# A change to a kernel

A Trainium2 kernel in Tile. Each change is traced through the code before it is run; then its result is given, and at the end why.

## The inputs

The reference program's inputs, by name, type and shape:

~~~text
x: float32 [16, 256, 28, 28]
L0_conv_centroids1: float32 [256, 16, 9]
L0_conv_wsub1: float32 [256, 9, 256]
L0_conv_bn1_gamma: float32 [256]
L0_conv_bn1_beta: float32 [256]
L0_conv_bn1_mean: float32 [256]
L0_conv_bn1_var: float32 [256]
L0_conv_centroids2: float32 [256, 16, 9]
L0_conv_wsub2: float32 [256, 9, 256]
L0_conv_bn2_gamma: float32 [256]
L0_conv_bn2_beta: float32 [256]
L0_conv_bn2_mean: float32 [256]
L0_conv_bn2_var: float32 [256]
L0_conv_se_w1: float32 [256, 16]
L0_conv_se_b1: float32 [16]
L0_conv_se_w2: float32 [16, 256]
L0_conv_se_b2: float32 [256]
~~~

## The kernel

This version passes the check below.

~~~python
from contextlib import ExitStack
import concourse.bass as bass
import concourse.tile as tile
from concourse import mybir
from concourse.masks import make_block_diagonal
from concourse._compat import with_exitstack
F32 = mybir.dt.float32
AF = mybir.ActivationFunctionType
ALU = mybir.AluOpType
AX = mybir.AxisListType
PSUM = bass.MemoryType.PSUM
DRAM = bass.MemoryType.DRAM
P = 128
H = W = 28
HW = H * W
NPAD = (H + 2) * W
K = 16
NCH = 3
NRT = 88
NT = NRT // 4
NG = NT // 2
CPAD = NRT * NCH
GN_EPS = 1e-5
BN_EPS = 1e-5
PROW = [(v, 8) for v in range(7)] + [(24, 1), (27, 1)]
ONE = 30
MROW = (7, 15, 23)
NROW = [r for r in range(32) if r % 8 != 7][:27]
PXT = ((0, 384, 0, 384), (384, 400, 368, 416))
UNITS = ((0, 2), (2, 2), (4, 2), (6, 2), (8, 2), (10, 1))
def prow(j, s):
    base, step = PROW[j * 3 + s % 3]
    return base + step * (s // 3)
@with_exitstack
def kernel_body(
    ctx: ExitStack,
    tc: tile.TileContext,
    x: bass.AP,
    wd1: bass.AP,
    cw1: bass.AP,
    ws1: bass.AP,
    wd2: bass.AP,
    cw2: bass.AP,
    ws2: bass.AP,
    nhalf: bass.AP,
    mones: bass.AP,
    vec: bass.AP,
    se_w1: bass.AP,
    se_b1: bass.AP,
    se_w2: bass.AP,
    out: bass.AP,
):
    nc = tc.nc
    B, C, _ = x.shape
    NB = C // P
    RED = se_w1.shape[1]
    const = ctx.enter_context(tc.tile_pool(name="const", bufs=1))
    dram = ctx.enter_context(tc.tile_pool(name="dram", bufs=1, space=DRAM))
    drot = ctx.enter_context(tc.tile_pool(name="drot", bufs=3, space=DRAM))
    small = ctx.enter_context(tc.tile_pool(name="small", bufs=3))
    p_acc = ctx.enter_context(tc.tile_pool(name="p_acc", bufs=1, space=PSUM))
    p_ring = ctx.enter_context(tc.tile_pool(name="p_ring", bufs=6, space=PSUM))
    gmat = const.tile([P, P], F32, name="gmat")
    make_block_diagonal(nc, gmat, 8)
    ctx.enter_context(tc.manual_schedule())
    def bank(name):
        return p_ring.tile([P, 512], F32, tag="ps", name=name)
    def view(t, off, dims):
        return bass.AP(t.tensor, t.offset + off, [list(d) for d in dims])
    DX = CPAD * NPAD
    d_home = [dram.tile([3 * CPAD, NPAD], F32, name=f"home{i}") for i in range(2)]
    d_pat = [dram.tile([NRT * 32, HW], F32, name=f"pat{i}") for i in range(3)]
    d_zero = dram.tile([2, NPAD], F32, name="zero")
    nc.scalar.preload_act_table_set("natural_log_exp_and_others")
    xpool = ctx.enter_context(tc.tile_pool(name="xpool", bufs=2))
    def load_x(b):
        t = xpool.tile([P, NB, HW], F32, tag="xt", name="xt")
        nc.gpsimd.dma_start(t, x[b].rearrange("(b p) n -> p b n", p=P))
        xs[b] = t
    xs = {}
    load_x(0)
    def zeros(dims):
        return view(d_zero, 0, dims)
    def clear_home(i):
        t = d_home[i]
        nc.scalar.dma_start(view(t, 0, [[NPAD, 3 * CPAD], [29 * W, 2], [1, W]]), zeros([[0, 3 * CPAD], [0, 2], [1, W]]))
        nc.scalar.dma_start(view(t, C * NPAD, [[DX, 3], [NPAD, CPAD - C], [1, NPAD]]), zeros([[0, 3], [0, CPAD - C], [1, NPAD]]))
    def clear_pat(i):
        t = d_pat[i]
        nc.scalar.dma_start(view(t, 7 * HW, [[32 * HW, NRT], [8 * HW, 4], [1, HW]]), zeros([[0, NRT], [0, 4], [1, HW]]))
        nc.scalar.dma_start(view(t, ONE * HW, [[32 * HW, NRT], [1, HW]]), view(d_zero, NPAD, [[0, NRT], [1, HW]]))
    with tc.tile_pool(name="zo", bufs=1) as zpool:
        zo = zpool.tile([2, NPAD], F32, name="zo")
        nc.vector.memset(zo, 1.0)
        nc.vector.memset(zo[0:1], 0.0)
        nc.scalar.dma_start(d_zero, zo)
    clear_home(0)
    clear_pat(0)
    nc.vector.tensor_scalar_mul(gmat, gmat, 1.0 / 8.0)
    mhalf = const.tile([P, NB], F32, name="mhalf")
    nc.vector.memset(mhalf, -0.5)
    def load(ap, name):
        t = const.tile(list(ap.shape), F32, name=name)
        nc.sync.dma_start(t, ap)
        return t
    vecs = load(vec, "vecs")
    nhalf_sb = load(nhalf, "nhalf_sb")
    mones_sb = load(mones, "mones_sb")
    wd = [load(wd1, "wd0")]
    cw = [load(cw1, "cw0")]
    ws = [load(ws1, "ws0")]
    wd.append(load(wd2, "wd1"))
    cw.append(load(cw2, "cw1"))
    ws.append(load(ws2, "ws1"))
    w1_sb = const.tile([P, NB, RED], F32, name="w1_sb")
    nc.sync.dma_start(w1_sb, se_w1.rearrange("(b p) r -> p b r", p=P))
    w2_sb = load(se_w2, "w2_sb")
    b1_sb = const.tile([RED, 1], F32, name="b1_sb")
    nc.sync.dma_start(b1_sb, se_b1.rearrange("(p o) -> p o", o=1))
    nb2_sb = const.tile([P, NB], F32, name="nb2_sb")
    nc.vector.tensor_scalar_mul(nb2_sb, vecs[:, :, 8], -1.0)
    def rsqrt(dst, src, eps, n):
        t = small.tile([P, n], F32, name="rs_t")
        nc.gpsimd.tensor_scalar(t, src, eps, None, op0=ALU.add)
        nc.gpsimd.tensor_tensor(dst, t, mhalf[:, :n], ALU.pow)
    bn = []
    for l in range(2):
        ga, be, mu, va = (vecs[:, :, 4 * l + i] for i in range(4))
        sc = const.tile([P, NB], F32, name=f"bnsc{l}")
        sh = const.tile([P, NB], F32, name=f"bnsh{l}")
        rsqrt(sc, va, BN_EPS, NB)
        nc.vector.tensor_mul(sc, sc, ga)
        nc.vector.tensor_mul(sh, mu, sc)
        nc.vector.tensor_sub(sh, be, sh)
        bn.append((sc, sh))
    def setup_codes(l):
        wf = wd[l].rearrange("p t m -> p (t m)")
        n = NT * 64
        for c0 in range(0, n, 416):
            m = min(416, n - c0)
            sq = tpool.tile([P, 416], F32, tag="z", name="sq")
            nc.gpsimd.tensor_tensor(sq[:, :m], wf[:, c0 : c0 + m], wf[:, c0 : c0 + m], ALU.mult)
            ps = bank("sqp")
            nc.tensor.matmul(ps[:, :m], lhsT=nhalf_sb, rhs=sq[:, :m], start=True, stop=True)
            nc.vector.tensor_add(wf[:, c0 : c0 + m], wf[:, c0 : c0 + m], ps[:, :m])
        nc.vector.tensor_add(wd[l], wd[l], mones_sb.unsqueeze(1).to_broadcast([P, NT, 64]))
    hpool = ctx.enter_context(tc.tile_pool(name="hpool", bufs=1))
    ppool = ctx.enter_context(tc.tile_pool(name="ppool", bufs=5))
    tpool = ctx.enter_context(tc.tile_pool(name="tpool", bufs=4))
    epool = ctx.enter_context(tc.tile_pool(name="epool", bufs=6))
    npool = ctx.enter_context(tc.tile_pool(name="npool", bufs=4))
    rpool = ctx.enter_context(tc.tile_pool(name="rpool", bufs=2))
    mxs = [const.tile([P, 8, 32], F32, name=f"mx{i}") for i in range(2)]
    for t in mxs:
        nc.vector.memset(t, 0.0)
    sides = {dx: const.tile([P, NB, HW], F32, name=f"side{dx}") for dx in (0, 2)}
    for t in sides.values():
        nc.gpsimd.memset(t, 0.0)
    gst = {}
    nrm = {}
    def gn_stats(b):
        st = small.tile([P, NB, 2, 6], F32, name="gn_st")
        mv = small.tile([P, NB, 2], F32, name="gn_mv")
        for k in range(NB):
            for i in range(2):
                nc.vector.bn_stats(st[:, k, i, :], xs[b][:, k, i * (HW // 2) : (i + 1) * (HW // 2)])
            nc.vector.bn_aggr(mv[:, k, :], st[:, k])
        gst[b] = mv
    def gn_mean(b):
        mv = gst[b]
        ps = bank("gnp")[:, : 2 * NB]
        nc.tensor.matmul(ps, lhsT=gmat, rhs=mv.rearrange("p b t -> p (b t)"), start=True, stop=True)
        gm = small.tile([P, NB, 2], F32, name="gn_gm", bufs=6)
        nc.vector.tensor_copy(gm.rearrange("p b t -> p (b t)"), ps)
        dv = small.tile([P, NB], F32, name="gn_dv")
        nc.vector.tensor_sub(dv, mv[:, :, 0], gm[:, :, 0])
        nc.vector.tensor_mul(dv, dv, dv)
        gst[b] = gm, dv
    def gn_var(b):
        gm, dv = gst.pop(b)
        ps = bank("gnp")[:, :NB]
        nc.tensor.matmul(ps, lhsT=gmat, rhs=dv, start=True, stop=True)
        var = small.tile([P, NB], F32, name="gn_var")
        nc.vector.tensor_add(var, gm[:, :, 1], ps)
        rstd = small.tile([P, NB], F32, name="gn_rstd", bufs=6)
        rsqrt(rstd, var, GN_EPS, NB)
        nrm[b] = gm, rstd
    homes = {}
    def gn_apply(b):
        gm, rstd = nrm[b]
        xt = xs.pop(b)
        for k in range(NB):
            nc.gpsimd.tensor_scalar(
                xt[:, k], xt[:, k], gm[:, k, 0:1], rstd[:, k : k + 1], op0=ALU.subtract, op1=ALU.mult
            )
        homes[0, b] = xt
    def pat_of(l, b):
        if l == 0:
            return d_pat[2 if b == 1 else 0]
        return d_pat[0 if b == B - 1 else 1]
    def shift(l, b, dx, k):
        img = homes[l, b][:, k].rearrange("p (r w) -> p r w", w=W)
        to = sides[dx][:, k].rearrange("p (r w) -> p r w", w=W)
        if dx == 0:
            nc.gpsimd.tensor_copy(to[:, :, 1:W], img[:, :, 0 : W - 1])
        else:
            nc.gpsimd.tensor_copy(to[:, :, 0 : W - 1], img[:, :, 1:W])
    def to_home(l, b, dx):
        src = homes[l, b] if dx == 1 else sides[dx]
        nc.gpsimd.dma_start(view(d_home[l], dx * DX + W, [[NPAD, P], [P * NPAD, NB], [1, HW]]), src)
    def to_pat(l, b, n):
        dx, j = (1, 0, 2)[n // 3], n % 3
        base, step = PROW[j * 3 + dx]
        nc.gpsimd.dma_start(
            view(pat_of(l, b), base * HW, [[32 * HW, NRT], [step * HW, 3], [1, HW]]),
            view(d_home[l], dx * DX + j * NPAD, [[3 * NPAD, NRT], [W, 3], [1, HW]]),
        )
    ys = {}
    se = {}
    def se_hidden(b):
        _, ysum = ys[b]
        ps = bank("sep")[:, :1]
        n = 0
        for k in range(NB):
            for i in range(2):
                nc.tensor.matmul(
                    ps[0:RED], lhsT=w1_sb[:, k, :], rhs=ysum[:, k, i : i + 1],
                    start=(n == 0), stop=(n == 2 * NB - 1),
                )
                n += 1
        hid = small.tile([RED, 1], F32, name="se_hid")
        nc.scalar.activation(hid, ps[0:RED], AF.Relu, bias=b1_sb, scale=1.0 / HW)
        se[b] = hid
    def se_gate(b):
        hid = se[b]
        ps = bank("sep")[:, :NB]
        for k in range(NB):
            nc.tensor.matmul(
                ps[:, k : k + 1], lhsT=w2_sb[:, k * P : (k + 1) * P], rhs=hid, start=True, stop=True
            )
        gt = small.tile([P, NB], F32, name="se_gt")
        for k in range(NB):
            nc.scalar.activation(
                gt[:, k : k + 1], ps[:, k : k + 1], AF.Exp, bias=nb2_sb[:, k : k + 1], scale=-1.0
            )
        nc.vector.tensor_scalar_add(gt, gt, 1.0)
        nc.vector.reciprocal(gt, gt)
        gm, rstd = nrm[b]
        nb = small.tile([P, NB], F32, name="se_nb")
        nc.vector.tensor_mul(nb, gm[:, :, 0], rstd)
        nc.vector.tensor_scalar_mul(nb, nb, -1.0)
        se[b] = gt, nb
    def finish(b, k):
        gt, nb = se[b]
        y, _ = ys[b]
        _, rstd = nrm[b]
        xt = xs[b]
        nc.scalar.activation(y[:, k], y[:, k], AF.Identity, bias=nb[:, k : k + 1], scale=gt[:, k : k + 1])
        nc.vector.scalar_tensor_tensor(y[:, k], xt[:, k], rstd[:, k : k + 1], y[:, k], op0=ALU.mult, op1=ALU.add)
        nc.vector.scalar_tensor_tensor(y[:, k], y[:, k], 0.0, xt[:, k], op0=ALU.max, op1=ALU.add)
    def store(b):
        nc.gpsimd.dma_start(out[b].rearrange("(b p) n -> p b n", p=P), ys.pop(b)[0])
        for d in (se, nrm, xs):
            d.pop(b)
    def patches(u):
        g0, ng = u["span"]
        px, n, wpx, wn = u["px"]
        pt = ppool.tile([P, 4, 416], F32, tag="pt", name="pt")
        nc.gpsimd.dma_start(
            pt[:, : 2 * ng, :wn],
            view(pat_of(u["l"], u["b"]), 2 * g0 * P * HW + wpx, [[HW, P], [P * HW, 2 * ng], [1, wn]]),
        )
        u["pt"] = pt
        u["mx"] = mxs[u["n"] % 2]
    def logits(u, gi, first, rows, n):
        l, g = u["l"], u["span"][0] + gi
        bs = [bank("lg") for _ in range(4)]
        for i in range(4):
            for h in range(2):
                nc.tensor.matmul(
                    bs[i][64 * h : 64 * h + 64, :n],
                    lhsT=wd[l][32 * i : 32 * i + rows, 2 * g + h, :],
                    rhs=u["pt"][32 * i : 32 * i + rows, 2 * gi + h, first : first + n],
                    start=True, stop=True,
                )
        return bs
    def a_logits(u, gi):
        u["lg", gi] = logits(u, gi, 0, 31, u["px"][3])
    def a_turn(u, gi):
        n = u["px"][3]
        zs = []
        for i in range(4):
            z = tpool.tile([P, 416], F32, tag="z", name="z")
            nc.vector.transpose(z[:, :n], u["lg", gi][i][:, :n])
            zs.append(z)
        u["z", gi] = zs
        del u["lg", gi]
    def a_max(u, gi):
        n = u["px"][3]
        for i, z in enumerate(u.pop(("z", gi))):
            nc.vector.tensor_reduce(
                u["mx"][:, 4 * gi + i].rearrange("p (c b) -> p b c", c=2)[:, : n // 32],
                z[:, :n].rearrange("p (b c k) -> p b c k", c=2, k=K),
                axis=AX.X, op=ALU.max,
            )
    def m_turn(u):
        ng = u["span"][1]
        mt = small.tile([P, 8, 32], F32, name="mt")
        nc.vector.transpose(
            mt[:, : 4 * ng].rearrange("p a b -> p (a b)"), u["mx"][:, : 4 * ng].rearrange("p a b -> p (a b)")
        )
        u["mt"] = mt
    def m_out(u):
        ng = u["span"][1]
        d = drot.tile([2 * 8 * 64, 32], F32, tag="dm", name="dm")
        for h in range(2):
            nc.sync.dma_start(
                view(d, h * 16384, [[32, 64], [2048, 4 * ng], [1, 32]]), u["mt"][64 * h : 64 * h + 64, : 4 * ng]
            )
        u["dm"] = d
    def m_in(u):
        px, n, wpx, _ = u["px"]
        ng = u["span"][1]
        for h in range(2):
            nc.sync.dma_start(
                u["pt"][7::8, h : 2 * ng : 2, px - wpx : px - wpx + n],
                view(u["dm"], h * 16384 + px - wpx, [[512, 16], [8192, ng], [1, n]]),
            )
    def b_logits(u, gi):
        px, n, wpx, _ = u["px"]
        u["lg", gi] = logits(u, gi, px - wpx, 31, n)
    def b_exp(u, gi):
        n = u["px"][1]
        es = []
        for bk in u.pop(("lg", gi)):
            e = epool.tile([P, 400], F32, tag="e", name="e")
            nc.scalar.activation(e[:, :n], bk[:, :n], AF.Exp, scale=2.0)
            es.append(e)
        u["e", gi] = es
    def b_num(u, gi):
        l, g, n = u["l"], u["span"][0] + gi, u["px"][1]
        bs = [bank("nm") for _ in range(2)]
        for i, e in enumerate(u.pop(("e", gi))):
            for h in range(2):
                nc.tensor.matmul(
                    bs[h][32 * i : 32 * i + 32, :n],
                    lhsT=cw[l][64 * h : 64 * h + 64, g, i, :],
                    rhs=e[64 * h : 64 * h + 64, :n],
                    start=True, stop=True,
                )
        u["nm", gi] = bs
    def b_keep(u, gi):
        n, ng = u["px"][1], u["span"][1]
        if gi == 0:
            u["q"] = npool.tile([P, 4 * 400], F32, tag="q", name="q")
        for h, bk in enumerate(u.pop(("nm", gi))):
            nc.scalar.copy(u["q"][:, (2 * gi + h) * n : (2 * gi + h + 1) * n], bk[:, :n])
    def s_out(u):
        m = 2 * u["span"][1] * u["px"][1]
        u["ds"] = drot.tile([16, 1600], F32, tag="ds", name="ds")
        nc.sync.dma_start(view(u["ds"], 0, [[m, 16], [1, m]]), u["q"][7::8, :m])
    def s_in(u):
        m = 2 * u["span"][1] * u["px"][1] // 8
        u["sp"] = small.tile([P, 200], F32, name="sp")
        nc.sync.dma_start(u["sp"][:, :m], view(u["ds"], 0, [[m, P], [1, m]]))
    def r_make(u):
        m = 2 * u["span"][1] * u["px"][1] // 8
        sp = u["sp"][:, :m]
        nc.scalar.activation(sp, sp, AF.Ln)
        nc.scalar.activation(sp, sp, AF.Exp, scale=-1.0)
    def r_out(u):
        m = 2 * u["span"][1] * u["px"][1] // 8
        u["dr"] = drot.tile([16, 1600], F32, tag="dr", name="dr")
        nc.sync.dma_start(view(u["dr"], 0, [[m, P], [1, m]]), u["sp"][:, :m])
    def r_in(u):
        m = 2 * u["span"][1] * u["px"][1]
        u["rt"] = rts[u["n"] % 2]
        nc.sync.dma_start(u["rt"][7::8, :m], view(u["dr"], 0, [[m, 16], [1, m]]))
    MASK = [31] * 32
    for ni, r in enumerate(NROW):
        MASK[r] = MROW[ni // 9]
    for r in MROW:
        MASK[r] = r
    def c_scale(u, gi):
        n = u["px"][1]
        for h in range(2):
            a = (2 * gi + h) * n
            rb = rpool.tile([P, 400], F32, tag="rb", name="rb", bufs=3)
            nc.vector.stream_shuffle(rb[:, :n], u["rt"][:, a : a + n], MASK)
            nc.gpsimd.tensor_tensor(u["q"][:, a : a + n], u["q"][:, a : a + n], rb[:, :n], ALU.mult)
    def c_look(u, gi, o):
        l, g, n = u["l"], u["span"][0] + gi, u["px"][1]
        key = l, u["b"], u["pi"], o
        if g == 0:
            accs[key] = p_acc.tile([P, 512], F32, tag=f"acc{o}", name=f"acc{o}")
        for h in range(2):
            a = (2 * gi + h) * n
            nc.tensor.matmul(
                accs[key][:, :n], lhsT=ws[l][:, 2 * g + h, o * P : (o + 1) * P], rhs=u["q"][:, a : a + n],
                start=(g == 0 and h == 0), stop=(g == NG - 1 and h == 1),
            )
        if g == NG - 1:
            evacuate(u, o, accs.pop(key))
    accs = {}
    def evacuate(u, o, acc):
        l, b, pi = u["l"], u["b"], u["pi"]
        px, n = u["px"][:2]
        sc, sh = bn[l]
        if l == 0:
            if (1, b) not in homes:
                homes[1, b] = hpool.tile([P, NB, HW], F32, tag="h", name="h")
            nc.scalar.activation(
                homes[1, b][:, o, px : px + n], acc[:, :n], AF.Relu,
                bias=sh[:, o : o + 1], scale=sc[:, o : o + 1],
            )
        else:
            if b not in ys:
                y = hpool.tile([P, NB, HW], F32, tag="y", name="y")
                ysum = small.tile([P, NB, 2], F32, name="ysum")
                ys[b] = y, ysum
            y, ysum = ys[b]
            nc.scalar.activation(
                y[:, o, px : px + n], acc[:, :n], AF.Identity,
                bias=sh[:, o : o + 1], scale=sc[:, o : o + 1], accum_out=ysum[:, o, pi : pi + 1],
            )
    rts = [const.tile([P, 1600], F32, name=f"rt{i}") for i in range(2)]
    for t in rts:
        nc.gpsimd.memset(t, 0.0)
    stages = [(0, 0)]
    for b in range(B):
        if b + 1 < B:
            stages.append((0, b + 1))
        stages.append((1, b))
    NS = 2 * NG
    LB, LN, LC = 3, 4, 9
    jobs = {}
    def at(slot, half, f, *a):
        jobs.setdefault((slot, half), []).append((f, a))
    n = nu = 0
    for si, (l, b) in enumerate(stages):
        for pi, px in enumerate(PXT):
            for g0, ng in UNITS:
                u = {"l": l, "b": b, "pi": pi, "px": px, "span": (g0, ng), "n": nu}
                nu += 1
                for gi in range(ng):
                    s = n + gi
                    at(s, 0, a_logits, u, gi)
                    at(s, 1, a_turn, u, gi)
                    at(s, 8, a_max, u, gi)
                    at(s + LB, 5, b_logits, u, gi)
                    at(s + LB, 6, b_exp, u, gi)
                    at(s + LN, 3, b_num, u, gi)
                    at(s + LN, 4, b_keep, u, gi)
                    at(s + LC - 1, 6, c_scale, u, gi)
                    at(s + LC, 2, c_look, u, gi, 0)
                    at(s + LC, 7, c_look, u, gi, 1)
                at(n - 4, 9, patches, u)
                e = n + ng - 1
                at(e, 9, m_turn, u)
                at(e, 9, m_out, u)
                at(e + 1, 4, m_in, u)
                at(e + LN, 7, s_out, u)
                at(e + LN + 1, 1, s_in, u)
                at(e + LN + 1, 7, r_make, u)
                at(e + LN + 1, 9, r_out, u)
                at(e + LN + 2, 4, r_in, u)
                n += ng
    NSLOT = n
    def prep(l, b, t, near):
        at(t, 4, to_home, l, b, 1)
        for i, dx in enumerate((0, 2)):
            for k in range(NB):
                at(t + i, 4 + 2 * k, shift, l, b, dx, k)
            at(t + i, 7, to_home, l, b, dx)
        for i in range(9):
            at(t + 2 + (i // 2 if near else i), 8, to_pat, l, b, i)
    for si, (l, b) in enumerate(stages):
        t = si * NS
        if l == 0 and b >= 1:
            t0 = t - NS
            at(t0, 9, load_x, b)
            for k, f in enumerate((gn_stats, gn_mean, gn_var, gn_apply)):
                at(t0 + 2 + k, 9, f, b)
            prep(0, b, t0 + 6, False)
        if l == 1:
            near = b in (0, B - 1)
            prep(1, b, t - NS + (LC if near else 0), near)
            te = t + NS + LC
            at(te - 1, 9, load_x, b)
            at(te + 1, 9, se_hidden, b)
            at(te + 2, 9, se_gate, b)
            for k in range(NB):
                at(te + 3 + k, 9, finish, b, k)
            at(te + 5, 9, store, b)
    for f in (gn_stats, gn_mean, gn_var, gn_apply):
        f(0)
    to_home(0, 0, 1)
    for dx in (0, 2):
        for k in range(NB):
            shift(0, 0, dx, k)
        to_home(0, 0, dx)
    for i in range(9):
        to_pat(0, 0, i)
    setup_codes(0)
    at(0, 9, clear_pat, 2)
    at(2, 9, clear_home, 1)
    at(2, 9, clear_pat, 1)
    at(4, 9, setup_codes, 1)
    for key in sorted(jobs):
        for f, a in jobs[key]:
            f(*a)
_NAMES = ("L0_conv_centroids", "L0_conv_wsub")
def _lay_out(inputs):
    import numpy as np
    f = lambda n: np.asarray(inputs[n], dtype=np.float32)
    x = f("x")
    bsz, ch = x.shape[:2]
    arrays = {"in_x": x.reshape(bsz, ch, -1)}
    for l in ("1", "2"):
        cent, wsub = f(_NAMES[0] + l), f(_NAMES[1] + l)
        wd = np.zeros((P, NT, 64), np.float32)
        cw = np.zeros((P, NG, 4, 32), np.float32)
        ws = np.zeros((P, NT, ch), np.float32)
        for c in range(ch):
            rt, j = divmod(c, NCH)
            t, i = divmod(rt, 4)
            g, h = divmod(t, 2)
            for s in range(9):
                r = NROW[9 * j + s]
                wd[32 * i + prow(j, s), t, K * j : K * j + K] = cent[c, :, s]
                cw[64 * h + K * j : 64 * h + K * j + K, g, i, r] = cent[c, :, s]
                ws[32 * i + r, t] = wsub[c, s]
        for h in range(2):
            for j in range(4):
                cw[64 * h + K * j : 64 * h + K * j + K, :, :, 8 * j + 7] = 1.0
        arrays["in_wd" + l], arrays["in_cw" + l], arrays["in_ws" + l] = wd, cw, ws
    nhalf = np.zeros((P, P), np.float32)
    mones = np.zeros((P, 64), np.float32)
    for i in range(4):
        nhalf[32 * i : 32 * i + 32, 32 * i + ONE] = -0.5
        for j in range(NCH):
            mones[32 * i + MROW[j], K * j : K * j + K] = -1.0
    arrays["in_nhalf"], arrays["in_mones"] = nhalf, mones
    names = [f"L0_conv_bn{l}_{v}" for l in "12" for v in ("gamma", "beta", "mean", "var")] + ["L0_conv_se_b2"]
    arrays["in_vec"] = np.stack([f(n).reshape(-1, P).T for n in names], axis=2)
    for n in ("se_w1", "se_b1", "se_w2"):
        arrays["in_" + n] = f("L0_conv_" + n)
    return {n: np.ascontiguousarray(a) for n, a in arrays.items()}, x.shape
def kernel(**inputs):
    import concourse.bacc as _bacc
    import concourse.tile as _tile
    from concourse import mybir as _mybir
    from concourse.bass_utils import run_bass_kernel_spmd as _run
    nc = _bacc.Bacc("TRN2", target_bir_lowering=False, num_devices=1)
    arrays, shape = _lay_out(inputs)
    args = [nc.dram_tensor(n, a.shape, _mybir.dt.from_np(a.dtype), kind="ExternalInput").ap() for n, a in arrays.items()]
    flat = arrays["in_x"].shape
    args.append(nc.dram_tensor("out_0_dram", flat, _mybir.dt.float32, kind="ExternalOutput").ap())
    with _tile.TileContext(nc) as tc:
        kernel_body(tc, *args)
    r = _run(nc, [arrays], core_ids=[0])
    return r.results[0]["out_0_dram"].reshape(shape)
~~~

## The check

Each version is built for the chip and then run in the instruction-level simulator with its race detector on. The run must end, and the outputs must be finite and agree with the reference within bounds. A version can fail by a data race, a semaphore race, a deadlock, NaN or inf, wrong values, a read of memory that it has not written, or a refusal by the build. The simulator fills memory that was never written with NaN and refuses most reads of bytes that still belong to an earlier tile. Tile gives a tile its slot at its first write; tiles of one tag take their slots in the order in which the code first writes them, while other ready work may be reordered; a deadlock over slots is found when the kernel is built.

## Change 1, to the kernel above

~~~diff
--- before.py
+++ after.py
@@ -58,8 +58,6 @@
     dram = ctx.enter_context(tc.tile_pool(name="dram", bufs=1, space=DRAM))
     drot = ctx.enter_context(tc.tile_pool(name="drot", bufs=3, space=DRAM))
     small = ctx.enter_context(tc.tile_pool(name="small", bufs=3))
-    p_acc = ctx.enter_context(tc.tile_pool(name="p_acc", bufs=1, space=PSUM))
-    p_ring = ctx.enter_context(tc.tile_pool(name="p_ring", bufs=6, space=PSUM))
     gmat = const.tile([P, P], F32, name="gmat")
     make_block_diagonal(nc, gmat, 8)
     ctx.enter_context(tc.manual_schedule())
@@ -67,6 +65,106 @@
         return p_ring.tile([P, 512], F32, tag="ps", name=name)
     def view(t, off, dims):
         return bass.AP(t.tensor, t.offset + off, [list(d) for d in dims])
+    def bench():
+        PX = 392
+        with tc.tile_pool(name="bs", bufs=1) as bs, tc.tile_pool(name="bp", bufs=1, space=PSUM) as bp, tc.tile_pool(name="bd", bufs=1, space=DRAM) as bd:
+            w = bs.tile([P, P], F32, name="bw")
+            pt = bs.tile([P, 32, 420], F32, name="bpt")
+            e = bs.tile([P, 4, 512], F32, name="be")
+            f = bs.tile([P, 4, 512], F32, name="bf")
+            g = bs.tile([P, 4, 512], F32, name="bg")
+            ac = bs.tile([P, 8], F32, name="bac")
+            hm = bd.tile([256, 900], F32, name="bhome")
+            nc.vector.memset(w, 0.5)
+            nc.vector.memset(e, 0.5)
+            nc.vector.memset(f, 0.5)
+            nc.vector.memset(pt, 0.5)
+            banks = [bp.tile([P, 512], F32, name=f"bb{k}") for k in range(8)]
+            big = None
+            def mm(o, l, r):
+                nc.tensor.matmul(o, lhsT=l, rhs=r, start=True, stop=True)
+            def round32(n, order, strided=False):
+                for a in range(4):
+                    for b in range(4):
+                        i, c = (a, b) if order else (b, a)
+                        if strided:
+                            r = pt[32 * i : 32 * i + 32, c, :].rearrange("p (r w) -> p r w", w=30)[:, :, :28]
+                            o = banks[i][32 * c : 32 * c + 32, :PX].rearrange("p (r w) -> p r w", w=28)
+                        else:
+                            r = e[32 * i : 32 * i + 32, c, :n]
+                            o = banks[i][32 * c : 32 * c + 32, :n]
+                        mm(o, w[32 * i : 32 * i + 32, :32], r)
+            def col32(n):
+                for c in range(4):
+                    mm(banks[4][32 * c : 32 * c + 32, :n], w[:, :32], e[:, c, :n])
+            def full(n, k):
+                mm(banks[5][:, :n], w, e[:, k % 4, :n])
+            for k in range(10):
+                full(PX, k)
+            for order in (True, False):
+                for k in range(6):
+                    round32(PX, order)
+            for k in range(6):
+                round32(PX, True, True)
+            for k in range(6):
+                round32(504, True)
+            for k in range(6):
+                col32(PX)
+            for k in range(8):
+                full(PX, k)
+            for k in range(4):
+                round32(PX, True)
+                col32(PX)
+                round32(PX, True)
+                for j in range(5):
+                    full(PX, j)
+            for k in range(3):
+                nc.scalar.activation(f[:, k, :PX], banks[k][:, :PX], AF.Exp, scale=0.01)
+            for k in range(3):
+                nc.scalar.activation(f[:, k, :PX], banks[k][:, :PX], AF.Exp, scale=0.01, accum_out=ac[:, k : k + 1])
+            for k in range(3):
+                nc.scalar.activation(f[:, k, :PX], f[:, k, :PX], AF.Ln)
+            for k in range(3):
+                nc.vector.tensor_tensor(g[:, k, :PX], banks[k][:, :PX], f[:, k, :PX], ALU.mult)
+            for k in range(3):
+                nc.vector.stream_shuffle(g[:, k, :PX], f[:, k, :PX], [k] * 32)
+            nc.vector.stream_shuffle(g[:, 0:2, :], f[:, 0:2, :], [3] * 32)
+            nc.vector.reciprocal(g[:, 0, :PX], banks[0][:, :PX])
+            nc.vector.reciprocal(g[:, 1, :PX], banks[1][:, :PX])
+            nc.vector.tensor_reduce(ac[:, 4:5], banks[1][:, :PX], axis=AX.X, op=ALU.max)
+            nc.vector.transpose(g[:, 2, :416], banks[4][:, :416])
+            nc.gpsimd.tensor_tensor(e[:, 0, :PX], g[:, 0, :PX], g[:, 1, :PX], ALU.mult)
+            nc.gpsimd.tensor_tensor(e[:, 1, :PX], g[:, 1, :PX], g[:, 0, :PX], ALU.mult)
+            nc.gpsimd.memset(f[:, 3, :], -1.0)
+            nc.gpsimd.tensor_tensor(e[:, 2, :PX], g[:, 0, :PX], f[:, 3, :PX], ALU.pow)
+            nc.gpsimd.tensor_scalar(e[:, 3, :PX], g[:, 0, :PX], 1.0, 2.0, op0=ALU.add, op1=ALU.mult)
+            nc.gpsimd.dma_start(view(hm, 0, [[900 * 32, 8], [900, 32], [1, 900]]).rearrange("a b n -> (a b) n")[0:128], pt.rearrange("p a b -> p (a b)")[:, :900])
+            nc.gpsimd.dma_start(view(hm, 128 * 900, [[900, 128], [1, 900]]), pt.rearrange("p a b -> p (a b)")[:, :900])
+            def pat(eng, s0, ns):
+                for t in range(9):
+                    dy, dx = divmod(t, 3)
+                    r = (0, 4, 8, 12, 1, 5, 9, 13, 2)[t]
+                    eng.dma_start(
+                        pt[r::16, s0 : s0 + ns, :418],
+                        view(hm, s0 * 900 + dy * 30 + dx, [[32 * 900, 8], [900, ns], [1, 418]]),
+                    )
+            for k in range(2):
+                pat(nc.gpsimd, 0, 32)
+            for k in range(2):
+                for s0 in (0, 16):
+                    pat(nc.gpsimd, s0, 16)
+            for k in range(2):
+                pat(nc.sync, 0, 32)
+            for k in range(2):
+                for s0 in (0, 8, 16, 24):
+                    pat(nc.gpsimd, s0, 8)
+            fin = bs.tile([P, 512], F32, name="bfin")
+            nc.vector.tensor_copy(fin[:, :392], pt[:, 0, :392])
+            nc.vector.tensor_add(fin[:, :8], ac, ac)
+            nc.sync.dma_start(view(hm, 0, [[900, P], [1, 392]]), fin[:, :392])
+    bench()
+    p_acc = ctx.enter_context(tc.tile_pool(name="p_acc", bufs=1, space=PSUM))
+    p_ring = ctx.enter_context(tc.tile_pool(name="p_ring", bufs=6, space=PSUM))
     DX = CPAD * NPAD
     d_home = [dram.tile([3 * CPAD, NPAD], F32, name=f"home{i}") for i in range(2)]
     d_pat = [dram.tile([NRT * 32, HW], F32, name=f"pat{i}") for i in range(3)]
~~~

### Trace

1. The diff, hunk by hunk.
- Hunk 1 removes the PSUM pools `p_acc` (tags acc0, acc1) and `p_ring` (tag "ps", bufs=6) from the top of the body.
- Hunk 2 adds `bench()` with SBUF pool `bs` (w, pt, e, f, g, ac, fin), PSUM pool `bp` (eight tiles bb0..bb7 of [128, 512] fp32) and DRAM pool `bd` (hm, [256, 900]). It calls `bench()` once, then opens `p_acc` and `p_ring`. No semaphore is written by hand.

2. Does the move of the pools break a name or the PSUM budget? `bank()` looks up `p_ring` at call time, and its first call is in `gn_mean(0)`, after the new opening lines. `bp` holds eight tiles of 512 × 4 = 2048 bytes, one bank each, which is all 8 banks. It closes before `p_acc` (2 banks) and `p_ring` (6 banks) open, so neither phase exceeds 8.

3. SBUF space in the bench, per partition: w 512 B, pt 32 × 420 × 4 = 53,760 B, e, f and g 8,192 B each, ac 32 B, fin 2,048 B, about 81 KB. The pool closes before `xpool` and the later pools open. The total with `const` and `small` depends on how the builder stacks pools; `const` holds roughly wd 2 × 5.6 KB, cw 2 × 5.6 KB, ws 2 × 22.5 KB, sides 12.5 KB and rts 12.8 KB for C = 256, near 95 KB. The two together stay well below 208 KiB.

4. Who writes SBUF before the matmuls read it? `memset` covers w, e, f and pt whole. g and ac get no memset. The matmuls read only w, e and pt.

5. Matmul shapes and tile positions.
- `full(392, k)`: banks[5][:, :392] = w.T @ e[:, k % 4, :392]. Each value is 128 × 0.25 = 32.
- `round32`: lhsT `w[32*i : 32*i+32, :32]` and rhs start at partition 32i; the output is `banks[i][32*c : 32*c+32]`. Row tile i always writes bank i. The Trainium skill, "PSUM — Partial Sum Buffer", says different row tiles must not write one bank at once; here each has its own bank, in both orders. Values are 32 × 0.25 = 8.
- Strided form: 420 / 30 = 14 rows × 28 = 392 moving elements; the output 392 / 28 = 14 × 28. The shapes agree.
- `round32(504, True)` writes banks 0..3, columns 0..503, within 512.
- `col32(n)` is only ever called with `PX`: `mm(banks[4][32*c : 32*c+32, :n], ...)` writes banks[4] on all four quadrants, columns 0..391.
Every matmul has start=True and stop=True, so none accumulates on old bits.

6. ScalarE reads. Exp of banks[k][:, :392], k = 0, 1, 2: written, exp(0.08) ≈ 1.083. The second loop has `accum_out=ac[:, k : k + 1]`, writing ac columns 0, 1, 2. Ln gives back 0.08 in f[:, 0:3, :392]. All finite.

7. VectorE reads in order.
- `tensor_tensor(g[:, k, :PX], banks[k][:, :PX], f[:, k, :PX])`: one PSUM input, one SBUF input, which is legal; both written.
- `stream_shuffle` over f[:, k, :392], then f[:, 0:2, :] with all 512 columns: columns 392..511 hold 0.5 from the memset. This writes g[:, 0:2, :] whole.
- `reciprocal` of banks[0] and banks[1]: 1/8.
- `tensor_reduce(ac[:, 4:5], banks[1][:, :PX])` writes ac column 4.
- `nc.vector.transpose(g[:, 2, :416], banks[4][:, :416])`: a transpose from PSUM with 416 = 13 × 32 columns, the same form as `a_turn`, and a whole number of 32 × 32 blocks.
Are columns 392..415 of banks[4] written? The writers of banks[4] are the 6 + 4 calls of `col32(PX)`, each ending at column 391. `round32(504)` indexes `banks[i]` with i at most 3, and `full` uses banks[5]. No memset touches a PSUM tile. The transpose therefore reads 24 columns × 128 partitions, bytes 1568..1663 of the bank, that no instruction has written. This holds on every schedule.

8. GpSimd work. The multiplies, the pow and the tensor_scalar read g[:, 0:2, :392] and f[:, 3, :392], all in SBUF and written (0.125, and -1.0 from the memset). None has a PSUM operand. None reads g[:, 2], so the output of the transpose goes no further.

9. DMAs to hm. The first view has dims 8 × 32 × 900 with steps 28,800 and 900, which merge into 256 rows; `[0:128]` takes rows 0..127. The second starts at 128 × 900 and covers rows 128..255. The source is the first 900 of pt's 13,440 written elements. hm is written whole.

10. `pat` bounds. For s0 = 0, ns = 32, t = 8: offset 62, last element 7 × 28,800 + 31 × 900 + 62 + 417 = 229,979, below 230,400. For s0 = 24, ns = 8: 21,600 + 62 + 201,600 + 6,300 + 417 is the same 229,979. The destination `pt[r::16]` with r at most 13 has 8 partitions, and 418 ≤ 420. The nine r values are distinct. Repeated rounds rewrite the same bytes of one tile, and Tile adds the write-after-write waits from the access history. `view` builds on `t.tensor`, so the hm accesses name the same tensor.

11. The tail. `tensor_copy(fin[:, :392], pt[:, 0, :392])` reads written bytes. `nc.vector.tensor_add(fin[:, :8], ac, ac)` reads all eight columns of ac. Steps 6 and 7 write columns 0, 1, 2 and 4 only; columns 3, 5, 6 and 7 are never written. This is a second unwritten read, in SBUF. Its result goes through fin to hm and never reaches `out`.

12. The rest of the kernel is unchanged. Its pools reuse space after the bench pools are released, and `gmat` is built before the bench and scaled after it.

13. Weighing. No build refusal follows from the printed lines; banks[6] and banks[7] are declared and never used, and how the builder treats that is not printed. Two faults are certain: the read of banks[4] columns 392..415 (step 7) and the read of ac columns 3, 5, 6, 7 (step 11). The Trainium skill, "PSUM — Partial Sum Buffer", says the VectorE queue is strict FIFO, and the `ac` add writes over fin after the copy that waits on all `pat` DMAs, so the transpose is met first. Both are reads of memory the kernel has not written, though the NaN fill could instead be reported as NaN on the way. The forecast is a failure by unwritten read at the transpose. The bench is a timing stub, but the full kernel still follows it and is meant to give the right result.

Verdict before the run: it reads memory that it has not written, or goes out of bounds (chance of passing: 6 in 100).

### Result

The version read memory that it had not written, or went out of bounds.

~~~text
RuntimeError: Attempt to read data for psum tensor bb4_96 (id: 5) accessed memory that's partially uninitialized
~~~

## Trying a fix

Step 7 found this fault: the message's `bb4_96` is banks[4], whose columns 392 to 415 the 416-column transpose reads though every `col32(PX)` ends at 391. Step 11 names the same slip in `ac`, columns 3, 5, 6 and 7. Both need writers before their readers.

~~~diff
--- before.py
+++ after.py
@@ -80,4 +80,5 @@
             nc.vector.memset(f, 0.5)
             nc.vector.memset(pt, 0.5)
+            nc.vector.memset(ac, 0.0)
             banks = [bp.tile([P, 512], F32, name=f"bb{k}") for k in range(8)]
             big = None
@@ -133,4 +134,5 @@
             nc.vector.reciprocal(g[:, 1, :PX], banks[1][:, :PX])
             nc.vector.tensor_reduce(ac[:, 4:5], banks[1][:, :PX], axis=AX.X, op=ALU.max)
+            col32(416)
             nc.vector.transpose(g[:, 2, :416], banks[4][:, :416])
             nc.gpsimd.tensor_tensor(e[:, 0, :PX], g[:, 0, :PX], g[:, 1, :PX], ALU.mult)
~~~

`col32(416)` writes all four quadrants of banks[4] up to column 415 from written operands, so the transpose keeps its 416-column form and reads only fresh values. The memset covers all eight columns of `ac` before the accumulator writes. No tile is added; four matmuls and one memset are ordered by Tile. The remaining risk is a fault hidden behind the first, in the strided DMAs of `pat` or the handover to the later pools, but the traced bounds hold. Chance of passing: 88 in 100.

The patched version passed the check.

The pass confirms that both reads now find written bytes; the patched version was not run on a chip. `col32(416)` and the memset cure the faults by supplying the missing writers. The bench keeps its 416-column transpose and all its `PX` rounds, and gains four matmuls that the transpose waits for, plus a memset. No run tested either added line alone, so that `ac` would have failed next is not shown.

## Why change 1 failed

The deciding rule comes from the message and the check: a VectorE read of a tile, such as this transpose, must lie within bytes that the kernel has written in that tile, whether or not anything uses the result. Before the change, `a_turn` kept to it because it transposes exactly the `n` columns that `a_logits` wrote, both taken from `u["px"][3]`.

A chip would not object to the transpose: the Trainium skill, "PSUM — Partial Sum Buffer", states that unwritten PSUM bytes keep old data that VectorE can read, and nothing reads `g[:, 2]` afterwards, so `out` is untouched.

The trace in hindsight. Step 7 decided it, and step 11 found the other unwritten read. Step 13 overstates one wait: the copy into `fin` reads only `pt[:, 0, :392]`, which the `pat` calls with `s0` of 8, 16 or 24 do not write, so its data does not depend on all `pat` DMAs. The transpose still comes before the `ac` add in the VectorE queue. The result settles two doubts of step 13: the unwritten read is reported as such rather than as NaN, and the unused `banks[6]` and `banks[7]` do not stop the build. Step 3 rested on C = 256, which is printed in the shape of the input `x` and agrees with the two output blocks that `c_look` writes (`o` = 0 and 1), and on unprinted pool stacking; the build confirms only that the space fits. The failing run stopped before the `ac` read of step 11, and the patched version writes `ac` whole with a memset first.

To carry over. When added code reads a tile, list the instructions that write that particular tile before the read, and check that the partitions and columns they cover together include the whole read. A PSUM read whose width is rounded up to whole 32-column blocks is one place where this slips. Do the same column by column for a small accumulator tile such as `ac` that is read whole.
